# A change to a kernel

A Trainium2 kernel in raw Bass. Each change is traced through the code before it is run; then its result is given, and at the end why.

## The inputs

From the reference program:

~~~python
kernel_name = 'mk_gnn_preln_d1_gnn_r8_c4ee98'
_drawn_inputs = setup_inputs
def setup_inputs(seed: int=0):
    np.random.seed(seed)
    _w = jnp.asarray
    def _rec_inputs():
        import jax
        import jax.numpy as jnp
        _gk = jax.random.key(seed)
        x = -0.000202 + 1 * jax.random.normal(jax.random.fold_in(_gk, 1), (6250, 128), jnp.float32)
        src = jax.random.randint(jax.random.fold_in(_gk, 2), (200000,), 0, 6250, jnp.int32)
        dst = jnp.minimum((6250 * jax.random.uniform(jax.random.fold_in(_gk, 3), (200000,)) ** 2.0).astype(jnp.int32), 49999)
        _o = jnp.argsort(dst, stable=True)
        src = src[_o]
        dst = dst[_o]
        edge_attr_4 = -0.000107899 + 1.00008 * jax.random.normal(jax.random.fold_in(_gk, 11), (200000, 4), jnp.float32)
        edge_attr_8 = jax.random.uniform(jax.random.fold_in(_gk, 12), (200000, 8), jnp.float32, 0.0, 1)
        return (x, src, dst, edge_attr_4, edge_attr_8)
    x, src, dst, edge_attr_4, edge_attr_8 = _rec_inputs()
    def _L0_gnn_setup():
        import jax, jax.numpy as jnp
        import numpy as np
        MUL = 32
        N_NODES = 6250
        N_EDGES = 100000
        R3 = np.sqrt(3.0).astype(np.float32)
        key = jax.random.key(seed)
        ks = jax.random.split(key, 12)
        inp = {}
        inp['node_feats'] = jax.random.normal(ks[0], (N_NODES, 4 * MUL), dtype=jnp.float32)
        inp['edge_attrs'] = jax.random.normal(ks[1], (N_EDGES, 4), dtype=jnp.float32)
        inp['edge_feats'] = jax.random.uniform(ks[2], (N_EDGES, 8), dtype=jnp.float32)
        inp['edge_index'] = jax.random.randint(ks[3], (2, N_EDGES), 0, N_NODES)
        inp['W_up_s'] = jax.random.normal(ks[4], (MUL, MUL), dtype=jnp.float32)
        inp['W_up_v'] = jax.random.normal(ks[5], (MUL, MUL), dtype=jnp.float32)
        inp['A1'] = jax.random.normal(ks[6], (8, 64), dtype=jnp.float32) / np.sqrt(8.0)
        inp['b1'] = jnp.zeros((64,), dtype=jnp.float32)
        inp['A2'] = jax.random.normal(ks[7], (64, 64), dtype=jnp.float32) / np.sqrt(64.0)
        inp['b2'] = jnp.zeros((64,), dtype=jnp.float32)
        inp['A3'] = jax.random.normal(ks[8], (64, 4 * MUL), dtype=jnp.float32) * (10.0 * np.sqrt(6.0 / (64 + 4 * MUL)))
        inp['W_out_s'] = jax.random.normal(ks[9], (2 * MUL, MUL), dtype=jnp.float32)
        inp['W_out_v'] = jax.random.normal(ks[10], (2 * MUL, MUL), dtype=jnp.float32)
        return inp
    _L0_gnn_all = _L0_gnn_setup()
    _L0_gnn_in = {k: v for k, v in _L0_gnn_all.items() if k in ('W_up_s', 'W_up_v', 'A1', 'b1', 'A2', 'b2', 'A3', 'W_out_s', 'W_out_v')}
    del _L0_gnn_all
    return {'x': x, 'src': src, 'dst': dst, 'edge_attr_4': edge_attr_4, 'edge_attr_8': edge_attr_8, 'L0_gnn_W_up_s': _L0_gnn_in['W_up_s'], 'L0_gnn_W_up_v': _L0_gnn_in['W_up_v'], 'L0_gnn_A1': _L0_gnn_in['A1'], 'L0_gnn_b1': _L0_gnn_in['b1'], 'L0_gnn_A2': _L0_gnn_in['A2'], 'L0_gnn_b2': _L0_gnn_in['b2'], 'L0_gnn_A3': _L0_gnn_in['A3'], 'L0_gnn_W_out_s': _L0_gnn_in['W_out_s'], 'L0_gnn_W_out_v': _L0_gnn_in['W_out_v']}
def setup_inputs(seed=0):
    import zlib
    import numpy as np
    out = dict(_drawn_inputs(seed))
    spreads = {'L0_gnn_b1': (0.0, 0.1), 'L0_gnn_b2': (0.0, 0.1)}
    factors = {}
    for name, (base, spread) in spreads.items():
        noise = np.random.default_rng([zlib.crc32(name.encode()), seed]).standard_normal(out[name].shape)
        drawn = base * np.exp(spread * noise) if base else spread * noise
        out[name] = jnp.asarray(drawn.astype(out[name].dtype))
    for name, factor in factors.items():
        out[name] = (out[name] * factor).astype(out[name].dtype)
    return out
~~~

## The kernel

This version passes the check below. Parts that the changes do not touch are left out, as marked.

~~~python
from contextlib import ExitStack
import numpy as np
import concourse.bass as bass
from concourse import mybir
F32, I32 = mybir.dt.float32, mybir.dt.int32
ALU, ACT, AX = mybir.AluOpType, mybir.ActivationFunctionType, mybir.AxisListType
P = 128
MUL = 32
F = 4 * MUL
HID = 64
EF = 8
N_NODES, N_EDGES = 6250, 200000
NT = -(-N_NODES // P)
NPAD = NT * P
CT = 7
NCH = NT // CT
PIECES = [(0, 4), (4, 3)]
GROUP = 2 * P
QT = 4
QUADS = 4
OW = QT
TILES = QT * QUADS
BLOCK = TILES * P
BODY = 2
QB = BODY * QUADS
NJ = -(-N_EDGES // (BLOCK * BODY))
NB = NJ * BODY
NW = NB * BLOCK // GROUP
HT = TILES // 2
EPAD = NB * BLOCK
W = 32
GP = 112
XW = NPAD + W
MAX_ROUNDS = NPAD // W + 1
PICK_SLOT = QT * QB - 1
PICK_STEPS = 6
PICK_BLOCKS = [NT * c // PICK_STEPS for c in range(PICK_STEPS + 1)]
SLOTS = 2
MSG_SLOTS = 4
HOT_SLOTS = 4
OCTS = QB // 2
CH = 2 * F
WINDOW_LAG = 2 * OW
EPS = 1e-5
MLP_HALF = HT * P // 2
MLP_WEIGHT_LOADS = 2 * 5
OUT_WEIGHT_LOADS = 2 + 3 * 2
OCT_EDGES = 2 * QT * P
LAST_EDGES = N_EDGES - (NJ - 1) * BODY * BLOCK
MSG_CREDIT = QB
SCATTER_CREDIT = MSG_SLOTS
W_CREDIT = QB
SUMS_CREDIT = 2
TURN_CREDIT = 2
OUT_CREDIT = 2
ADD_CREDIT = 2 * OW
SRC_CREDIT = 16
PICKED_CREDIT = 1
HALF_CREDIT = 2
def quad_tiles(p):
    o, half = divmod(p, 2)
    begins = [o * OCT_EDGES + w * GROUP + half * P for w in range(OW)]
    return sum(b < LAST_EDGES for b in begins)
def quad_gathers(p):
    return QT - 1 if QT * (p + 1) - 1 == PICK_SLOT else QT
def gnn_layer_kernel(nc, x, xT, src, dst, dst_groups, picks, attr, efT, Wus, Wuv, A1, b1, A2, b2, A3, Wos, Wov, outT):
    table = nc.dram_tensor("node_table", (NPAD, F), F32, kind="Internal").ap()
    starts_dram = nc.dram_tensor("window_starts", (1, NW), F32, kind="Internal").ap()
    spans_dram = nc.dram_tensor("window_spans", (1, NW), F32, kind="Internal").ap()
    ctx = ExitStack()
    with ctx:
        def sb(name, shape, dt=F32):
            return ctx.enter_context(nc.sbuf_tensor(name, shape, dt))
        def pb(name, shape):
            return ctx.enter_context(nc.psum_tensor(name, shape, F32))
        def sem(name):
            return ctx.enter_context(nc.semaphore(name))
# ... lines 78 to 82 left out
        a3_bd = sb("a3_bd", [2 * HID, 2 * F])
        b1_sb = sb("b1_sb", [2 * HID, 1])
        b2_sb = sb("b2_sb", [2 * HID, 1])
# ... lines 86 to 106 left out
        scaled_eps = sb("scaled_eps", [P, 1])
        std = sb("std", [P, NT])
        rstd = sb("rstd", [P, NT])
        rows = sb("rows", [P, QT * QB, F])
        msgs = sb("msgs", [P, MSG_SLOTS, QT, 2, F])
        onehot = sb("onehot", [P, HOT_SLOTS, HT, 4, W])
        rel = sb("rel", [P, HT])
        sums = sb("sums", [P, 2, CH + F])
        sums_t = sb("sums_t", [P, 2, 2, P])
        h1 = sb("h1", [2 * HID, 2, MLP_HALF])
        h2 = sb("h2", [2 * HID, BODY, 2, MLP_HALF])
        ef_in = sb("ef_in", [2 * EF, BODY, 2 * MLP_HALF])
        attr_in = sb("attr_in", [P, BODY, TILES * 4])
        dst_in = sb("dst_in", [P, BODY, TILES], I32)
        picks_in = sb("picks_in", [P, P], I32)
        node_i = sb("node_i", [P, NT], I32)
        src_in = sb("src_in", [P, BODY, TILES], I32)
        x_sb = sb("x_sb", [P, NT, F])
# ... lines 125 to 129 left out
        ps2 = pb("ps2", [P, 1, 512])
# ... lines 131 to 159 left out
        table_stored = sem("table_stored")
# ... lines 161 to 166 left out
        round_step = sem("round_step")
        ef_loaded = [sem(f"ef_loaded{b}") for b in range(BODY)]
        attr_loaded = [sem(f"attr_loaded{b}") for b in range(BODY)]
        src_loaded = [sem(f"src_loaded{b}") for b in range(BODY)]
        gathered = [sem(f"gathered{p}") for p in range(QB)]
        src_again = sem("src_again")
        picks_loaded = sem("picks_loaded")
        pick_ready = sem("pick_ready")
        pick_used = sem("pick_used")
        picked = sem("picked")
        slots_claimed = sem("slots_claimed")
        l1_done = sem("l1_done")
        h1_ready = sem("h1_ready")
        l2_done = sem("l2_done")
        h2_ready = sem("h2_ready")
        w_ready = sem("w_ready")
        msgs_ready = sem("msgs_ready")
        rel_ready = sem("rel_ready")
        eq_ready = sem("eq_ready")
        onehot_ready = sem("onehot_ready")
        scatter_done = sem("scatter_done")
        sums_copied = sem("sums_copied")
        sums_turned = sem("sums_turned")
        turned_copied = sem("turned_copied")
        out_ready = sem("out_ready")
        window_added = sem("window_added")
        out_stored = sem("out_stored")
        round_sems = [round_step, *ef_loaded, *attr_loaded, *src_loaded, *gathered, src_again, picks_loaded, pick_ready, pick_used, picked, slots_claimed, l1_done, h1_ready, l2_done,
                      h2_ready, w_ready, msgs_ready, rel_ready, eq_ready, onehot_ready, scatter_done, sums_copied, sums_turned, turned_copied, out_ready,
                      window_added]
        with nc.Block() as block:
# ... lines 198 to 412 left out
        with nc.Fori(0, rounds):
            with nc.Block() as block:
                @block.sync
                def _(sp):
                    def load_ef(j, b):
                        sp.dma_start(ef_in[:, b, :], efT[bass.ds(j * BODY + b, 1), :, :].rearrange("a p n -> (a p) n")
                                     ).then_inc(ef_loaded[b], 16)
                    def load_attr(j, b):
                        n = bass.ds(j * BODY + b, 1)
                        sp.dma_start(attr_in[:, b, :], attr[n, :, :].rearrange("a p n -> (a p) n")).then_inc(attr_loaded[b], 16)
                        sp.dma_start(dst_in[:, b, :], dst[n, :, :].rearrange("a p n -> (a p) n")).then_inc(attr_loaded[b], 16)
                    def load_src(j, b):
                        sp.dma_start(src_in[:, b, :], src[bass.ds(j * BODY + b, 1), :, :].rearrange("a p n -> (a p) n")
                                     ).then_inc(src_loaded[b], 16)
                    def load_picks(j):
                        sp.dma_start(picks_in[:, :], picks[bass.ds(j, 1), :].broadcast_to([P, P])).then_inc(picks_loaded, 16)
                    load_picks(0)
                    for b in range(BODY):
                        sp.sem_inc(src_loaded[b], SRC_CREDIT)
                    for b in range(BODY):
                        load_ef(0, b)
                        load_attr(0, b)
                    sp.wait_ge(pick_ready, PICK_STEPS)
                    load_picks(1)
                    with sp.Fori(0, NJ - 1) as j:
                        for b in range(BODY):
                            last_quad = b * QUADS + QUADS - 1
                            sp.wait_ge(gathered[last_quad], j * 16 * quad_gathers(last_quad) + 16 * quad_gathers(last_quad))
                            load_src(j + 1, b)
                            sp.wait_ge(l1_done, j * 2 * BODY + 2 * b + 2)
                            load_ef(j + 1, b)
                            sp.wait_ge(onehot_ready, j * 2 * BODY + 2 * b + 2)
                            load_attr(j + 1, b)
                        sp.wait_ge(pick_ready, j * PICK_STEPS + 2 * PICK_STEPS)
                        load_picks(j + 2)
                    for p in range(QB):
                        sp.wait_ge(gathered[p], (NJ - 1) * 16 * quad_gathers(p) + 16 * quad_tiles(p))
                    for b in range(BODY):
# ... lines 451 to 453 left out
                def _(pool):
                    pool.wait_ge(table_stored, 16 * NCH * len(PIECES))
                    def gather(j, p, tiles=QT):
# ... lines 457 to 461 left out
                        for t in range(tiles):
                            at = QT * k + t
                            pool.indirect_dma_start(
                                out=rows[:, QT * p + t, :], out_offset=None, in_=table,
                                in_offset=bass.IndirectOffsetOnAxis(ap=src_in[:, b, at:at + 1], axis=0),
                            ).then_inc(gathered[p], 16)
                    with pool.Fori(0, NJ - 1) as j:
                        for p in range(QB):
                            gather(j, p, quad_gathers(p))
                    for p in range(QB):
                        gather(NJ - 1, p, quad_tiles(p))
                    for p in range(QB):
                        pool.wait_ge(gathered[p], (NJ - 1) * 16 * quad_gathers(p) + 16 * quad_tiles(p))
                    pool.dma_reset()
                @block.scalar
                def _(act):
# ... lines 478 to 481 left out
                    def silu_1(j, o):
                        m = j * OCTS + o
                        act.wait_ge(l1_done, m + 1)
                        act.wait_ge(l2_done, m + 1)
                        act.activation(h1[:, o % 2, :], ps1[:, 0, :], ACT.Silu, bias=b1_sb[:, 0:1]).then_inc(h1_ready, 1)
                    def silu_2(j, o):
                        m = j * OCTS + o
                        b, h = divmod(o, 2)
                        act.wait_ge(l2_done, m + 1 + HALF_CREDIT)
                        act.wait_ge(w_ready, j * QB + 2 * o + 2)
                        act.activation(h2[:, b, h, :], ps2[:, 0, :], ACT.Silu, bias=b2_sb[:, 0:1]).then_inc(h2_ready, 1)
                    def copy_sums(j, o, picks=True):
                        act.wait_ge(scatter_done, j * QB + 2 * o + 2 + SCATTER_CREDIT)
                        act.wait_ge(sums_turned, j * OCTS + o + 1)
                        cols = CH + F if picks and o < PICK_STEPS // 2 else CH
                        if cols > CH:
                            act.wait_ge(picked, j * 2 + (1 if o == 2 else 0) + PICKED_CREDIT)
                        act.activation(sums[:, o % 2, 0:cols], pss[:, o % 2, 0:cols], ACT.Copy).then_inc(sums_copied, 1)
                    def copy_turned(j, o):
                        act.wait_ge(sums_turned, j * OCTS + o + 1 + TURN_CREDIT)
                        act.wait_ge(out_ready, j * OCTS + o + 1)
                        act.activation(sums_t[:, o % 2], pst.rearrange("p (k n) -> p k n", k=2),
                                       ACT.Copy).then_inc(turned_copied, 1)
                    def iteration(j, first=False, last=False):
                        for o in range(OCTS):
                            ahead = (j, o + 2) if o + 2 < OCTS else (j + 1, o + 2 - OCTS)
                            before = not (first and o == 0)
                            if before:
                                copy_sums(j, o - 1, not last)
                            if not (last and o + 2 >= OCTS):
                                silu_1(*ahead)
                            if before:
                                copy_turned(j, o - 1)
                            if not (last and o + 2 >= OCTS):
                                silu_2(*ahead)
                    for o in range(2):
                        silu_1(0, o)
# ... lines 519 to 521 left out
                    with act.Fori(1, NJ - 1) as j:
                        iteration(j)
                    iteration(NJ - 1, last=True)
                    copy_sums(NJ - 1, OCTS - 1, False)
                    copy_turned(NJ - 1, OCTS - 1)
                @block.vector
                def _(dve):
                    dve.sem_inc(msgs_ready, MSG_CREDIT)
# ... lines 530 to 544 left out
                            start_now[:, bass.ds(j * 2 * QB + g * OW, OW)].unsqueeze(1).broadcast_to([P, 2, OW]),
                            ALU.subtract).then_inc(rel_ready, 1)
                    def equal(j, g):
                        dve.wait_ge(rel_ready, j * 4 + g + 1)
                        dve.tensor_tensor(eq, iota_ps.unsqueeze(1).broadcast_to([P, HT, W]),
                                          rel[:, :].unsqueeze(2).broadcast_to([P, HT, W]),
                                          ALU.is_equal).then_inc(eq_ready, 1)
                    def scale(j, g):
                        b, h = divmod(g, 2)
                        dve.wait_ge(eq_ready, j * 4 + g + 1)
                        dve.tensor_tensor(
                            onehot[:, g, :, :, :],
                            eq.unsqueeze(2).broadcast_to([P, HT, 4, W]),
                            attr_in[:, b, h * 4 * HT:(h + 1) * 4 * HT].rearrange("p (t c) -> p t c", c=4)
                            .unsqueeze(3).broadcast_to([P, HT, 4, W]),
                            ALU.mult).then_inc(onehot_ready, 1)
                    def pick_blocks(j, c):
                        if c == 0:
                            dve.wait_ge(picks_loaded, j * 16 + 16)
                        n = slice(PICK_BLOCKS[c], PICK_BLOCKS[c + 1])
                        nt = PICK_BLOCKS[c + 1] - PICK_BLOCKS[c]
                        dve.tensor_tensor(pick[:, n, :], picks_in[:, :].unsqueeze(1).broadcast_to([P, nt, P]),
                                          node_ps[:, n].unsqueeze(2).broadcast_to([P, nt, P]),
                                          ALU.is_equal).then_inc(pick_ready, 1)
                    def place_picked(j, n):
                        dve.wait_ge(sums_copied, j * OCTS + 2 + n + SUMS_CREDIT)
                        dve.wait_ge(picked, j * 2 + n + PICKED_CREDIT)
                        so_far = rows[:, PICK_SLOT, :] if n else sums[:, 1, CH:CH + F]
                        dve.tensor_tensor(rows[:, PICK_SLOT, :], so_far, sums[:, 0, CH:CH + F],
                                          ALU.add).then_inc(picked, 1)
                        if n:
                            dve.wait_ge(picked, j * 2 + 2 + PICKED_CREDIT)
                    def messages(j, p, tiles):
                        dve.wait_ge(gathered[p], j * 16 * quad_gathers(p) + 16 * tiles)
                        dve.wait_ge(w_ready, j * QB + p + 1 + W_CREDIT)
                        dve.wait_ge(scatter_done, j * QB + p + 1)
                        g = rows[:, QT * p:QT * (p + 1), :].rearrange("p t (c u) -> p t c u", c=4)
                        m = msgs[:, p % MSG_SLOTS].rearrange("p t k (c u) -> p t k c u", c=4)
                        w = psw[:, p % SLOTS]
                        dve.tensor_tensor(m[:, :, :, 0, :], g[:, :, 0, :].unsqueeze(2).broadcast_to([P, QT, 2, MUL]),
# ... lines 585 to 589 left out
                    def add_window(j, n):
                        o, i = divmod(n, OW)
                        (start,) = nc.values_load_multi_w_load_instructions(
                            start_at[0:1, bass.ds(j * 2 * QB + n, 1)], engines=[mybir.EngineType.DVE],
                            min_val=0, max_val=NPAD,
                            skip_runtime_bounds_check_because="the round's first steps clamp the starts")[1]
                        if i == 0:
                            dve.wait_ge(out_ready, j * OCTS + o + 1 + OUT_CREDIT)
                        dve.wait_ge(window_added, j * 2 * QB + n + ADD_CREDIT)
                        at = xT_sb[:, bass.ds(start, W)]
                        dve.tensor_tensor(at, at, pso[:, i * W:(i + 1) * W], ALU.add).then_inc(window_added, 1)
                    def iteration(j, first=False, last=False):
                        for p in range(QB):
                            g = p // 2 + 1
                            ahead = (j + g // 4, g % 4) if not (last and 2 * g >= QB) else None
                            n = 2 * p - WINDOW_LAG
                            if p % 2 == 0 and not (first and n < 0):
                                for i in range(OW):
                                    add_window(j, n + i)
                            if not last and p in (QB - 3, QB - 1):
                                place_picked(j, (p - QB + 3) // 2)
                            messages(j, p, quad_tiles(p) if last else quad_gathers(p))
                            if not last and 1 <= p <= PICK_STEPS:
                                dve.wait_ge(pick_used, j * PICK_STEPS + p)
                                pick_blocks(j + 1, p - 1)
                            if ahead and p % 2 == 0:
                                relative(*ahead)
                                equal(*ahead)
                            elif ahead:
                                scale(*ahead)
# ... lines 620 to 625 left out
                    with dve.Fori(1, NJ - 1) as j:
                        iteration(j)
                    iteration(NJ - 1, last=True)
                    for n in range(2 * QB - WINDOW_LAG, 2 * QB):
                        add_window(NJ - 1, n)
                @block.tensor
                def _(pe):
# ... lines 633 to 648 left out
                    def layer_3(j, p):
                        o, half = divmod(p, 2)
                        b, h = divmod(o, 2)
                        pe.wait_ge(h2_ready, j * OCTS + o + 1 + HALF_CREDIT)
                        pe.wait_ge(msgs_ready, j * QB + p - 1 + MSG_CREDIT)
                        for i in range(2):
                            last = nc.tensor.matmul(
                                psw[:, p % SLOTS, 2 * i:2 * i + 2].rearrange("p b c d e -> p (b c d e)"),
                                h2[:, b, h, (2 * half + i) * P:(2 * half + i + 1) * P], a3_bd[:, :], start=True, stop=True)
                        last.then_inc(w_ready, 1)
                    def scatter(j, p):
                        o, half = divmod(p, 2)
# ... lines 661 to 664 left out
                        for c in range(4):
                            for w in range(OW):
# ... lines 667 to 670 left out
                                else:
                                    moving = m[:, 1, :].rearrange("p (k u) -> p k u", k=4)[:, 0:c + 1:c, :]
                                    to = acc.rearrange("p (k u) -> p k u", k=8)[:, 3 + c:8:4 - c, :]
                                last = nc.tensor.matmul(to, onehot[:, o, QT * half + w, c, :], moving,
                                                        start=(half == 0 and c == 0), stop=(half == 1 and c == 3),
                                                        skip_group_check=True)
                        last.then_inc(scatter_done, 1)
                    def pick_rows(j, p):
                        pe.wait_ge(pick_ready, j * PICK_STEPS + p + 1)
                        o = p // 2
                        for t in range(PICK_BLOCKS[p], PICK_BLOCKS[p + 1]):
                            last = nc.tensor.matmul(pss[:, o % 2, CH:CH + F], pick[:, t, :], tab_sb[:, t, :],
                                                    start=False, stop=(p % 2 == 1 and t == PICK_BLOCKS[p + 1] - 1),
                                                    skip_group_check=True)
                        last.then_inc(pick_used, 1)
                    def turn(j, o):
                        pe.wait_ge(sums_copied, j * OCTS + o + 1 + SUMS_CREDIT)
                        pe.wait_ge(window_added, j * 2 * QB + OW * o + ADD_CREDIT)
                        pe.wait_ge(turned_copied, j * OCTS + o + TURN_CREDIT)
                        for k in range(2):
                            last = nc.tensor.transpose(pst[:, k * P:(k + 1) * P], sums[:, o % 2, k * P:(k + 1) * P],
                                                       identity[:, :])
                        last.then_inc(sums_turned, 1)
                    def project(j, o):
                        pe.wait_ge(turned_copied, j * OCTS + o + 1 + TURN_CREDIT)
                        for k in range(2):
                            last = nc.tensor.matmul(pso, w_out[:, k, :], sums_t[:, o % 2, k, :],
                                                    start=(k == 0), stop=(k == 1))
                        last.then_inc(out_ready, 1)
                    def iteration(j, first=False, last=False):
                        for p in range(QB):
                            o, half = divmod(p, 2)
                            ahead = (j, o + 2) if o + 2 < OCTS else (j + 1, o + 2 - OCTS)
                            if p + 1 < QB:
                                layer_3(j, p + 1)
                            elif not last:
                                layer_3(j + 1, 0)
                            if half == 1 and not (first and o == 0):
                                project(j, o - 1)
                            if not (last and o + 2 >= OCTS):
                                (layer_1, layer_2)[half](*ahead)
                            if half == 0 and not (first and o == 0):
                                turn(j, o - 1)
                            if half == 0:
                                scatter(j, p)
                            if not last and p < PICK_STEPS:
                                pick_rows(j, p)
                            if half == 1:
                                scatter(j, p)
# ... lines 720 to 725 left out
                    with pe.Fori(1, NJ - 1) as j:
                        iteration(j)
                    iteration(NJ - 1, last=True)
                    turn(NJ - 1, OCTS - 1)
                    project(NJ - 1, OCTS - 1)
            first_sem, last_sem = round_sems[0].num, round_sems[-1].num
            assert last_sem - first_sem == len(round_sems) - 1
            nc.all_engine_barrier(sems_to_clear=range(first_sem, last_sem + 1))
        with nc.Block() as block:
            @block.sync
            def _(sp):
                sp.dma_start(outT, xT_sb[:, 0:NPAD]).then_inc(out_stored, 16)
                sp.wait_ge(out_stored, 16)
FEATURES = np.concatenate([np.arange(MUL)] + [MUL + 3 * np.arange(MUL) + i for i in range(3)])
WEIGHT_COLUMNS = np.concatenate([MUL * k + np.arange(MUL) for k in (0, 2, 1, 3)])
def kernel(x, src, dst, edge_attr_4, edge_attr_8, L0_gnn_W_up_s, L0_gnn_W_up_v, L0_gnn_A1, L0_gnn_b1, L0_gnn_A2,
# ... lines 742 to 744 left out
    x, src, dst = np.asarray(x), np.asarray(src), np.asarray(dst)
    attr, ef = np.asarray(edge_attr_4), np.asarray(edge_attr_8)
    pad = EPAD - N_EDGES
    x_pad = np.pad(x, ((0, NPAD - N_NODES), (0, 0)))
    dst_pad = np.pad(dst, (0, pad), mode="edge")
    octs = lambda a: a.reshape(NB, OCTS // BODY, OW, 2, P, -1).transpose(0, 1, 3, 2, 4, 5)
    tiles = lambda a: np.ascontiguousarray(octs(a).reshape(NB, TILES, P, -1).transpose(0, 2, 1, 3).reshape(NB, P, -1))
    senders = tiles(np.pad(src, (0, pad)))
    picks = senders.reshape(NJ, BODY, P, TILES)[:, PICK_SLOT // TILES, :, PICK_SLOT % TILES]
    arrays = {
        "x": x_pad,
        "xT": np.ascontiguousarray(x_pad[:, FEATURES].T),
        "src": senders,
        "picks": np.pad(picks, ((0, 1), (0, 0))),
        "dst": tiles(dst_pad),
        "dst_groups": dst_pad.reshape(GP, NW // GP, GROUP),
        "attr": tiles(np.pad(attr, ((0, pad), (0, 0)))),
        "efT": np.ascontiguousarray(octs(np.pad(ef, ((0, pad), (0, 0)))).reshape(NB, TILES // 2, 2, P, EF)
                                    .transpose(0, 2, 4, 1, 3).reshape(NB, 2 * EF, BLOCK // 2)),
        "Wus": np.asarray(L0_gnn_W_up_s),
        "Wuv": np.asarray(L0_gnn_W_up_v),
        "A1": np.asarray(L0_gnn_A1),
# ... lines 767 to 774 left out
    args = {n: nc.dram_tensor(f"in_{n}", a.shape, mybir.dt.from_np(a.dtype), kind="ExternalInput").ap()
            for n, a in arrays.items()}
    outT = nc.dram_tensor("out_T", (F, NPAD), F32, kind="ExternalOutput").ap()
# ... lines 778 to 784 left out
~~~

## The check

Each version is built for the chip and then run in the instruction-level simulator with its race detector on. The run must end, and the outputs must be finite and agree with the reference within bounds. A version can fail by a data race, a semaphore race, a deadlock, NaN or inf, wrong values, a read of memory that it has not written, or a refusal by the build. The simulator fills memory that was never written with NaN and refuses most reads of bytes that still belong to an earlier tile.

## Change 1, to the kernel above

~~~diff
--- before.py
+++ after.py
@@ -21,18 +21,26 @@
 OW = QT
 TILES = QT * QUADS
 BLOCK = TILES * P
-BODY = 2
+BODY = 4
 QB = BODY * QUADS
-NJ = -(-N_EDGES // (BLOCK * BODY))
-NB = NJ * BODY
+NB = -(-N_EDGES // (BLOCK * 2)) * 2
+NJ = -(-NB // BODY)
+NBP = NJ * BODY
+LAST_QUADS = (NB - (NJ - 1) * BODY) * QUADS
+LAST_OCTS = LAST_QUADS // 2
+RING = 2 * QUADS
+HBUF = 2
 NW = NB * BLOCK // GROUP
 HT = TILES // 2
-EPAD = NB * BLOCK
+EPAD = NBP * BLOCK
 W = 32
 GP = 112
 XW = NPAD + W
 MAX_ROUNDS = NPAD // W + 1
-PICK_SLOT = QT * QB - 1
+PICK_SLOT = QT * RING - 1
+SINGLE_SLOT = PICK_SLOT + 1
+SINGLE_PART = P // BODY
+PICKS = QB // RING
 PICK_STEPS = 6
 PICK_BLOCKS = [NT * c // PICK_STEPS for c in range(PICK_STEPS + 1)]
 SLOTS = 2
@@ -47,9 +55,9 @@
 OUT_WEIGHT_LOADS = 2 + 3 * 2
 OCT_EDGES = 2 * QT * P
 LAST_EDGES = N_EDGES - (NJ - 1) * BODY * BLOCK
-MSG_CREDIT = QB
+MSG_CREDIT = RING
 SCATTER_CREDIT = MSG_SLOTS
-W_CREDIT = QB
+W_CREDIT = RING
 SUMS_CREDIT = 2
 TURN_CREDIT = 2
 OUT_CREDIT = 2
@@ -62,8 +70,12 @@
     begins = [o * OCT_EDGES + w * GROUP + half * P for w in range(OW)]
     return sum(b < LAST_EDGES for b in begins)
 def quad_gathers(p):
-    return QT - 1 if QT * (p + 1) - 1 == PICK_SLOT else QT
-def gnn_layer_kernel(nc, x, xT, src, dst, dst_groups, picks, attr, efT, Wus, Wuv, A1, b1, A2, b2, A3, Wos, Wov, outT):
+    if p == QB - 1:
+        return QT - 2
+    return QT - 1 if p % RING == RING - 1 else QT
+def quad_slot(p):
+    return QT * (p % RING) + (1 if p == QB - 1 else 0)
+def gnn_layer_kernel(nc, x, xT, src, dst, dst_groups, picks, singles, attr, efT, Wus, Wuv, A1, b1, A2, b2, A3, Wos, Wov, outT):
     table = nc.dram_tensor("node_table", (NPAD, F), F32, kind="Internal").ap()
     starts_dram = nc.dram_tensor("window_starts", (1, NW), F32, kind="Internal").ap()
     spans_dram = nc.dram_tensor("window_spans", (1, NW), F32, kind="Internal").ap()
@@ -107,17 +119,18 @@
         scaled_eps = sb("scaled_eps", [P, 1])
         std = sb("std", [P, NT])
         rstd = sb("rstd", [P, NT])
-        rows = sb("rows", [P, QT * QB, F])
+        rows = sb("rows", [P, SINGLE_SLOT + 1, F])
         msgs = sb("msgs", [P, MSG_SLOTS, QT, 2, F])
         onehot = sb("onehot", [P, HOT_SLOTS, HT, 4, W])
         rel = sb("rel", [P, HT])
         sums = sb("sums", [P, 2, CH + F])
         sums_t = sb("sums_t", [P, 2, 2, P])
         h1 = sb("h1", [2 * HID, 2, MLP_HALF])
-        h2 = sb("h2", [2 * HID, BODY, 2, MLP_HALF])
+        h2 = sb("h2", [2 * HID, HBUF, 2, MLP_HALF])
         ef_in = sb("ef_in", [2 * EF, BODY, 2 * MLP_HALF])
         attr_in = sb("attr_in", [P, BODY, TILES * 4])
         dst_in = sb("dst_in", [P, BODY, TILES], I32)
+        list_in = sb("list_in", [1, P], I32)
         picks_in = sb("picks_in", [P, P], I32)
         node_i = sb("node_i", [P, NT], I32)
         src_in = sb("src_in", [P, BODY, TILES], I32)
@@ -170,6 +183,9 @@
         src_loaded = [sem(f"src_loaded{b}") for b in range(BODY)]
         gathered = [sem(f"gathered{p}") for p in range(QB)]
         src_again = sem("src_again")
+        list_loaded = sem("list_loaded")
+        singles_claimed = sem("singles_claimed")
+        singles_gathered = [sem(f"singles_gathered{b}") for b in range(BODY)]
         picks_loaded = sem("picks_loaded")
         pick_ready = sem("pick_ready")
         pick_used = sem("pick_used")
@@ -191,7 +207,7 @@
         out_ready = sem("out_ready")
         window_added = sem("window_added")
         out_stored = sem("out_stored")
-        round_sems = [round_step, *ef_loaded, *attr_loaded, *src_loaded, *gathered, src_again, picks_loaded, pick_ready, pick_used, picked, slots_claimed, l1_done, h1_ready, l2_done,
+        round_sems = [round_step, *ef_loaded, *attr_loaded, *src_loaded, *gathered, src_again, list_loaded, singles_claimed, *singles_gathered, picks_loaded, pick_ready, pick_used, picked, slots_claimed, l1_done, h1_ready, l2_done,
                       h2_ready, w_ready, msgs_ready, rel_ready, eq_ready, onehot_ready, scatter_done, sums_copied, sums_turned, turned_copied, out_ready,
                       window_added]
         with nc.Block() as block:
@@ -424,8 +440,35 @@
                     def load_src(j, b):
                         sp.dma_start(src_in[:, b, :], src[bass.ds(j * BODY + b, 1), :, :].rearrange("a p n -> (a p) n")
                                      ).then_inc(src_loaded[b], 16)
+                    def load_list(j):
+                        sp.dma_start(list_in[:, :], singles[bass.ds(j, 1), :]).then_inc(list_loaded, 16)
+                    def claim_singles(j):
+                        sp.wait_ge(list_loaded, j * 16 + 16)
+                        sp.sem_inc(singles_claimed, 1)
+                        sp.wait_ge(msgs_ready, j * QB + MSG_CREDIT)
+                        sp.sem_inc(singles_claimed, 1)
+                    def gather_singles(b):
+                        e0 = b * SINGLE_PART
+                        nodes = nc.values_load_multi_w_load_instructions(
+                            list_in[0:1, e0:e0 + SINGLE_PART], engines=[mybir.EngineType.SP], min_val=0, max_val=NPAD - 1,
+                            skip_runtime_bounds_check_because="the senders are node numbers")[1]
+                        for e, node in enumerate(nodes, e0):
+                            sp.dma_start(rows[e:e + 1, SINGLE_SLOT, :], table[bass.ds(node, 1), :]
+                                         ).then_inc(singles_gathered[b], 16)
+                    def load_block(j, b):
+                        last_quad = b * QUADS + QUADS - 1
+                        sp.wait_ge(gathered[last_quad], j * 16 * quad_gathers(last_quad) + 16 * quad_gathers(last_quad))
+                        load_src(j + 1, b)
+                        sp.wait_ge(l1_done, j * OCTS + 2 * b + 2)
+                        load_ef(j + 1, b)
+                        sp.wait_ge(onehot_ready, j * OCTS + 2 * b + 2)
+                        load_attr(j + 1, b)
+                    def next_picks(j, i):
+                        sp.wait_ge(pick_ready, (j * PICKS + i + 2) * PICK_STEPS)
+                        load_picks(j * PICKS + i + 2)
                     def load_picks(j):
                         sp.dma_start(picks_in[:, :], picks[bass.ds(j, 1), :].broadcast_to([P, P])).then_inc(picks_loaded, 16)
+                    load_list(0)
                     load_picks(0)
                     for b in range(BODY):
                         sp.sem_inc(src_loaded[b], SRC_CREDIT)
@@ -434,17 +477,19 @@
                         load_attr(0, b)
                     sp.wait_ge(pick_ready, PICK_STEPS)
                     load_picks(1)
+                    sp.wait_ge(table_stored, 16 * NCH * len(PIECES))
                     with sp.Fori(0, NJ - 1) as j:
+                        claim_singles(j)
                         for b in range(BODY):
-                            last_quad = b * QUADS + QUADS - 1
-                            sp.wait_ge(gathered[last_quad], j * 16 * quad_gathers(last_quad) + 16 * quad_gathers(last_quad))
-                            load_src(j + 1, b)
-                            sp.wait_ge(l1_done, j * 2 * BODY + 2 * b + 2)
-                            load_ef(j + 1, b)
-                            sp.wait_ge(onehot_ready, j * 2 * BODY + 2 * b + 2)
-                            load_attr(j + 1, b)
-                        sp.wait_ge(pick_ready, j * PICK_STEPS + 2 * PICK_STEPS)
-                        load_picks(j + 2)
+                            gather_singles(b)
+                            if b == BODY - 1:
+                                load_list(j + 1)
+                            if b > 0:
+                                load_block(j, b - 1)
+                            if b == RING // QUADS:
+                                next_picks(j, 0)
+                        load_block(j, BODY - 1)
+                        next_picks(j, 1)
                     for p in range(QB):
                         sp.wait_ge(gathered[p], (NJ - 1) * 16 * quad_gathers(p) + 16 * quad_tiles(p))
                     for b in range(BODY):
@@ -462,13 +507,13 @@
                         for t in range(tiles):
                             at = QT * k + t
                             pool.indirect_dma_start(
-                                out=rows[:, QT * p + t, :], out_offset=None, in_=table,
+                                out=rows[:, quad_slot(p) + t, :], out_offset=None, in_=table,
                                 in_offset=bass.IndirectOffsetOnAxis(ap=src_in[:, b, at:at + 1], axis=0),
                             ).then_inc(gathered[p], 16)
                     with pool.Fori(0, NJ - 1) as j:
                         for p in range(QB):
                             gather(j, p, quad_gathers(p))
-                    for p in range(QB):
+                    for p in range(LAST_QUADS):
                         gather(NJ - 1, p, quad_tiles(p))
                     for p in range(QB):
                         pool.wait_ge(gathered[p], (NJ - 1) * 16 * quad_gathers(p) + 16 * quad_tiles(p))
@@ -489,13 +534,14 @@
                         b, h = divmod(o, 2)
                         act.wait_ge(l2_done, m + 1 + HALF_CREDIT)
                         act.wait_ge(w_ready, j * QB + 2 * o + 2)
-                        act.activation(h2[:, b, h, :], ps2[:, 0, :], ACT.Silu, bias=b2_sb[:, 0:1]).then_inc(h2_ready, 1)
+                        act.activation(h2[:, b % HBUF, h, :], ps2[:, 0, :], ACT.Silu, bias=b2_sb[:, 0:1]).then_inc(h2_ready, 1)
                     def copy_sums(j, o, picks=True):
                         act.wait_ge(scatter_done, j * QB + 2 * o + 2 + SCATTER_CREDIT)
                         act.wait_ge(sums_turned, j * OCTS + o + 1)
-                        cols = CH + F if picks and o < PICK_STEPS // 2 else CH
+                        k = o % (RING // 2)
+                        cols = CH + F if picks and k < PICK_STEPS // 2 else CH
                         if cols > CH:
-                            act.wait_ge(picked, j * 2 + (1 if o == 2 else 0) + PICKED_CREDIT)
+                            act.wait_ge(picked, (j * PICKS + o // (RING // 2)) * 2 + (1 if k == 2 else 0) + PICKED_CREDIT)
                         act.activation(sums[:, o % 2, 0:cols], pss[:, o % 2, 0:cols], ACT.Copy).then_inc(sums_copied, 1)
                     def copy_turned(j, o):
                         act.wait_ge(sums_turned, j * OCTS + o + 1 + TURN_CREDIT)
@@ -503,16 +549,16 @@
                         act.activation(sums_t[:, o % 2], pst.rearrange("p (k n) -> p k n", k=2),
                                        ACT.Copy).then_inc(turned_copied, 1)
                     def iteration(j, first=False, last=False):
-                        for o in range(OCTS):
+                        for o in range(LAST_OCTS if last else OCTS):
                             ahead = (j, o + 2) if o + 2 < OCTS else (j + 1, o + 2 - OCTS)
                             before = not (first and o == 0)
                             if before:
                                 copy_sums(j, o - 1, not last)
-                            if not (last and o + 2 >= OCTS):
+                            if not (last and o + 2 >= LAST_OCTS):
                                 silu_1(*ahead)
                             if before:
                                 copy_turned(j, o - 1)
-                            if not (last and o + 2 >= OCTS):
+                            if not (last and o + 2 >= LAST_OCTS):
                                 silu_2(*ahead)
                     for o in range(2):
                         silu_1(0, o)
@@ -522,8 +568,8 @@
                     with act.Fori(1, NJ - 1) as j:
                         iteration(j)
                     iteration(NJ - 1, last=True)
-                    copy_sums(NJ - 1, OCTS - 1, False)
-                    copy_turned(NJ - 1, OCTS - 1)
+                    copy_sums(NJ - 1, LAST_OCTS - 1, False)
+                    copy_turned(NJ - 1, LAST_OCTS - 1)
                 @block.vector
                 def _(dve):
                     dve.sem_inc(msgs_ready, MSG_CREDIT)
@@ -545,15 +591,15 @@
                             start_now[:, bass.ds(j * 2 * QB + g * OW, OW)].unsqueeze(1).broadcast_to([P, 2, OW]),
                             ALU.subtract).then_inc(rel_ready, 1)
                     def equal(j, g):
-                        dve.wait_ge(rel_ready, j * 4 + g + 1)
+                        dve.wait_ge(rel_ready, j * OCTS + g + 1)
                         dve.tensor_tensor(eq, iota_ps.unsqueeze(1).broadcast_to([P, HT, W]),
                                           rel[:, :].unsqueeze(2).broadcast_to([P, HT, W]),
                                           ALU.is_equal).then_inc(eq_ready, 1)
                     def scale(j, g):
                         b, h = divmod(g, 2)
-                        dve.wait_ge(eq_ready, j * 4 + g + 1)
+                        dve.wait_ge(eq_ready, j * OCTS + g + 1)
                         dve.tensor_tensor(
-                            onehot[:, g, :, :, :],
+                            onehot[:, g % HOT_SLOTS, :, :, :],
                             eq.unsqueeze(2).broadcast_to([P, HT, 4, W]),
                             attr_in[:, b, h * 4 * HT:(h + 1) * 4 * HT].rearrange("p (t c) -> p t c", c=4)
                             .unsqueeze(3).broadcast_to([P, HT, 4, W]),
@@ -566,19 +612,22 @@
                         dve.tensor_tensor(pick[:, n, :], picks_in[:, :].unsqueeze(1).broadcast_to([P, nt, P]),
                                           node_ps[:, n].unsqueeze(2).broadcast_to([P, nt, P]),
                                           ALU.is_equal).then_inc(pick_ready, 1)
-                    def place_picked(j, n):
-                        dve.wait_ge(sums_copied, j * OCTS + 2 + n + SUMS_CREDIT)
-                        dve.wait_ge(picked, j * 2 + n + PICKED_CREDIT)
+                    def place_picked(j, i, n):
+                        dve.wait_ge(sums_copied, j * OCTS + i * RING // 2 + 2 + n + SUMS_CREDIT)
+                        dve.wait_ge(picked, (j * PICKS + i) * 2 + n + PICKED_CREDIT)
                         so_far = rows[:, PICK_SLOT, :] if n else sums[:, 1, CH:CH + F]
                         dve.tensor_tensor(rows[:, PICK_SLOT, :], so_far, sums[:, 0, CH:CH + F],
                                           ALU.add).then_inc(picked, 1)
                         if n:
-                            dve.wait_ge(picked, j * 2 + 2 + PICKED_CREDIT)
-                    def messages(j, p, tiles):
+                            dve.wait_ge(picked, (j * PICKS + i) * 2 + 2 + PICKED_CREDIT)
+                    def messages(j, p, tiles, singles):
                         dve.wait_ge(gathered[p], j * 16 * quad_gathers(p) + 16 * tiles)
+                        if singles:
+                            for b in range(BODY):
+                                dve.wait_ge(singles_gathered[b], j * 16 * SINGLE_PART + 16 * SINGLE_PART)
                         dve.wait_ge(w_ready, j * QB + p + 1 + W_CREDIT)
                         dve.wait_ge(scatter_done, j * QB + p + 1)
-                        g = rows[:, QT * p:QT * (p + 1), :].rearrange("p t (c u) -> p t c u", c=4)
+                        g = rows[:, quad_slot(p):quad_slot(p) + QT, :].rearrange("p t (c u) -> p t c u", c=4)
                         m = msgs[:, p % MSG_SLOTS].rearrange("p t k (c u) -> p t k c u", c=4)
                         w = psw[:, p % SLOTS]
                         dve.tensor_tensor(m[:, :, :, 0, :], g[:, :, 0, :].unsqueeze(2).broadcast_to([P, QT, 2, MUL]),
@@ -599,19 +648,20 @@
                         at = xT_sb[:, bass.ds(start, W)]
                         dve.tensor_tensor(at, at, pso[:, i * W:(i + 1) * W], ALU.add).then_inc(window_added, 1)
                     def iteration(j, first=False, last=False):
-                        for p in range(QB):
+                        for p in range(LAST_QUADS if last else QB):
                             g = p // 2 + 1
-                            ahead = (j + g // 4, g % 4) if not (last and 2 * g >= QB) else None
+                            half, r = divmod(p, RING)
+                            ahead = (j + g // OCTS, g % OCTS) if not (last and 2 * g >= LAST_QUADS) else None
                             n = 2 * p - WINDOW_LAG
                             if p % 2 == 0 and not (first and n < 0):
                                 for i in range(OW):
                                     add_window(j, n + i)
-                            if not last and p in (QB - 3, QB - 1):
-                                place_picked(j, (p - QB + 3) // 2)
-                            messages(j, p, quad_tiles(p) if last else quad_gathers(p))
-                            if not last and 1 <= p <= PICK_STEPS:
-                                dve.wait_ge(pick_used, j * PICK_STEPS + p)
-                                pick_blocks(j + 1, p - 1)
+                            if not last and r in (RING - 3, RING - 1):
+                                place_picked(j, half, (r - RING + 3) // 2)
+                            messages(j, p, quad_tiles(p) if last else quad_gathers(p), not last and p == QB - 1)
+                            if not last and 1 <= r <= PICK_STEPS:
+                                dve.wait_ge(pick_used, (j * PICKS + half) * PICK_STEPS + r)
+                                pick_blocks(j * PICKS + half + 1, r - 1)
                             if ahead and p % 2 == 0:
                                 relative(*ahead)
                                 equal(*ahead)
@@ -626,7 +676,7 @@
                     with dve.Fori(1, NJ - 1) as j:
                         iteration(j)
                     iteration(NJ - 1, last=True)
-                    for n in range(2 * QB - WINDOW_LAG, 2 * QB):
+                    for n in range(2 * LAST_QUADS - WINDOW_LAG, 2 * LAST_QUADS):
                         add_window(NJ - 1, n)
                 @block.tensor
                 def _(pe):
@@ -654,7 +704,7 @@
                         for i in range(2):
                             last = nc.tensor.matmul(
                                 psw[:, p % SLOTS, 2 * i:2 * i + 2].rearrange("p b c d e -> p (b c d e)"),
-                                h2[:, b, h, (2 * half + i) * P:(2 * half + i + 1) * P], a3_bd[:, :], start=True, stop=True)
+                                h2[:, b % HBUF, h, (2 * half + i) * P:(2 * half + i + 1) * P], a3_bd[:, :], start=True, stop=True)
                         last.then_inc(w_ready, 1)
                     def scatter(j, p):
                         o, half = divmod(p, 2)
@@ -671,16 +721,17 @@
                                 else:
                                     moving = m[:, 1, :].rearrange("p (k u) -> p k u", k=4)[:, 0:c + 1:c, :]
                                     to = acc.rearrange("p (k u) -> p k u", k=8)[:, 3 + c:8:4 - c, :]
-                                last = nc.tensor.matmul(to, onehot[:, o, QT * half + w, c, :], moving,
+                                last = nc.tensor.matmul(to, onehot[:, o % HOT_SLOTS, QT * half + w, c, :], moving,
                                                         start=(half == 0 and c == 0), stop=(half == 1 and c == 3),
                                                         skip_group_check=True)
                         last.then_inc(scatter_done, 1)
                     def pick_rows(j, p):
-                        pe.wait_ge(pick_ready, j * PICK_STEPS + p + 1)
+                        i, r = divmod(p, RING)
+                        pe.wait_ge(pick_ready, (j * PICKS + i) * PICK_STEPS + r + 1)
                         o = p // 2
-                        for t in range(PICK_BLOCKS[p], PICK_BLOCKS[p + 1]):
+                        for t in range(PICK_BLOCKS[r], PICK_BLOCKS[r + 1]):
                             last = nc.tensor.matmul(pss[:, o % 2, CH:CH + F], pick[:, t, :], tab_sb[:, t, :],
-                                                    start=False, stop=(p % 2 == 1 and t == PICK_BLOCKS[p + 1] - 1),
+                                                    start=False, stop=(r % 2 == 1 and t == PICK_BLOCKS[r + 1] - 1),
                                                     skip_group_check=True)
                         last.then_inc(pick_used, 1)
                     def turn(j, o):
@@ -698,22 +749,22 @@
                                                     start=(k == 0), stop=(k == 1))
                         last.then_inc(out_ready, 1)
                     def iteration(j, first=False, last=False):
-                        for p in range(QB):
+                        for p in range(LAST_QUADS if last else QB):
                             o, half = divmod(p, 2)
                             ahead = (j, o + 2) if o + 2 < OCTS else (j + 1, o + 2 - OCTS)
-                            if p + 1 < QB:
+                            if p + 1 < (LAST_QUADS if last else QB):
                                 layer_3(j, p + 1)
                             elif not last:
                                 layer_3(j + 1, 0)
                             if half == 1 and not (first and o == 0):
                                 project(j, o - 1)
-                            if not (last and o + 2 >= OCTS):
+                            if not (last and o + 2 >= LAST_OCTS):
                                 (layer_1, layer_2)[half](*ahead)
                             if half == 0 and not (first and o == 0):
                                 turn(j, o - 1)
                             if half == 0:
                                 scatter(j, p)
-                            if not last and p < PICK_STEPS:
+                            if not last and p % RING < PICK_STEPS:
                                 pick_rows(j, p)
                             if half == 1:
                                 scatter(j, p)
@@ -726,8 +777,8 @@
                     with pe.Fori(1, NJ - 1) as j:
                         iteration(j)
                     iteration(NJ - 1, last=True)
-                    turn(NJ - 1, OCTS - 1)
-                    project(NJ - 1, OCTS - 1)
+                    turn(NJ - 1, LAST_OCTS - 1)
+                    project(NJ - 1, LAST_OCTS - 1)
             first_sem, last_sem = round_sems[0].num, round_sems[-1].num
             assert last_sem - first_sem == len(round_sems) - 1
             nc.all_engine_barrier(sems_to_clear=range(first_sem, last_sem + 1))
@@ -747,20 +798,22 @@
     pad = EPAD - N_EDGES
     x_pad = np.pad(x, ((0, NPAD - N_NODES), (0, 0)))
     dst_pad = np.pad(dst, (0, pad), mode="edge")
-    octs = lambda a: a.reshape(NB, OCTS // BODY, OW, 2, P, -1).transpose(0, 1, 3, 2, 4, 5)
-    tiles = lambda a: np.ascontiguousarray(octs(a).reshape(NB, TILES, P, -1).transpose(0, 2, 1, 3).reshape(NB, P, -1))
+    octs = lambda a: a.reshape(NBP, OCTS // BODY, OW, 2, P, -1).transpose(0, 1, 3, 2, 4, 5)
+    tiles = lambda a: np.ascontiguousarray(octs(a).reshape(NBP, TILES, P, -1).transpose(0, 2, 1, 3).reshape(NBP, P, -1))
     senders = tiles(np.pad(src, (0, pad)))
-    picks = senders.reshape(NJ, BODY, P, TILES)[:, PICK_SLOT // TILES, :, PICK_SLOT % TILES]
+    by_quad = senders.reshape(NJ, BODY, P, QUADS, QT).transpose(0, 1, 3, 4, 2).reshape(NJ, QB, QT, P)
+    picks = np.stack([by_quad[:, RING - 1, QT - 1], by_quad[:, QB - 1, QT - 2]], axis=1).reshape(NJ * PICKS, P)
     arrays = {
         "x": x_pad,
         "xT": np.ascontiguousarray(x_pad[:, FEATURES].T),
         "src": senders,
-        "picks": np.pad(picks, ((0, 1), (0, 0))),
+        "picks": picks,
+        "singles": np.ascontiguousarray(by_quad[:, QB - 1, QT - 1]),
         "dst": tiles(dst_pad),
-        "dst_groups": dst_pad.reshape(GP, NW // GP, GROUP),
+        "dst_groups": dst_pad[:NB * BLOCK].reshape(GP, NW // GP, GROUP),
         "attr": tiles(np.pad(attr, ((0, pad), (0, 0)))),
-        "efT": np.ascontiguousarray(octs(np.pad(ef, ((0, pad), (0, 0)))).reshape(NB, TILES // 2, 2, P, EF)
-                                    .transpose(0, 2, 4, 1, 3).reshape(NB, 2 * EF, BLOCK // 2)),
+        "efT": np.ascontiguousarray(octs(np.pad(ef, ((0, pad), (0, 0)))).reshape(NBP, TILES // 2, 2, P, EF)
+                                    .transpose(0, 2, 4, 1, 3).reshape(NBP, 2 * EF, BLOCK // 2)),
         "Wus": np.asarray(L0_gnn_W_up_s),
         "Wuv": np.asarray(L0_gnn_W_up_v),
         "A1": np.asarray(L0_gnn_A1),
~~~

### Trace

1. Hunks in order.
- Constants: BODY=4, QB=16, OCTS=8, NB=98, NJ=25, NBP=100, LAST_QUADS=8, LAST_OCTS=4, RING=8, NW=784, PICK_SLOT=31, SINGLE_SLOT=32, SINGLE_PART=32, PICKS=2.
- MSG_CREDIT=W_CREDIT=8.
- `quad_gathers`, new `quad_slot`, new argument `singles`.
- `rows` 33 slots, `h2` with HBUF, `list_in`; `ef_in`, `attr_in`, `dst_in`, `src_in` double.
- Semaphores `list_loaded`, `singles_claimed`, `singles_gathered`, all in `round_sems`.
- SP helpers: `load_list`, `claim_singles`, `gather_singles`, `load_block`, `next_picks`.
- SP loop rewritten, `table_stored` wait.
- Pool: `quad_slot`, LAST_QUADS tail.
- ACT: `b % HBUF`, `copy_sums` pick counts, LAST_OCTS bounds.
- DVE: OCTS counts, `g % HOT_SLOTS`, `place_picked`, `messages`, iteration.
- PE: `b % HBUF`, `o % HOT_SLOTS`, `pick_rows`, bounds.
- Host: NBP layout, `picks`, `singles`.

2. Left out: the heads of `gather`, `relative`, `scatter`, all of `layer_1`, `layer_2`, the credit increments and the SP tail. The diff has context gaps there, so they are unchanged; their constants are not guessed at.

3. Constants. Before the change NJ=49, NB=98, QB=8, OCTS=4. NB, NW and the credits keep their values. LAST_EDGES = 200000 − 24·8192 = 3392, and before 200000 − 48·4096 = 3392. `quad_tiles`: p=0: 4, p=1: 4, p=2: 4, p=3: begins 1152..1920, 4; p=4,5: 4; p=6: begins 3072, 3328, 2; p=7: 3200, 1; p≥8: 0. The final waits for p≥8 equal 24·16·quad_gathers(p), which the loop reaches. In the tail, slots 29..31 hold earlier finite rows and padded `attr` is zero.

4. Is the `rows` ring protected? Quad p and p+8 now share slots. `MSG_CREDIT` went from QB to RING, so a wait of the form j·QB+p+1 on `msgs_ready` would mean quad p−8 is finished. The wait itself is in the hidden head of `gather` and cannot be confirmed. Quad 15 reads slots 29..32: gathers fill 29 and 30, `place_picked(j,1,·)` fills 31, singles fill 32. Gathers into 29, 30 follow quad 7's read (28..31), which is the p−8 relation. Quad 7 of the next trip follows quad 15 likewise.

5. Slot 31 reuse. `place_picked(j,1,0)` at p=13 overwrites slot 31, read by `messages(j,7)`. Before, the same distance (p=7 to next p=5) held. `messages(j,11)` waits `scatter_done` ≥ j·16+12, which with credit 4 is scatter of quad 7, itself a consumer of those messages. The write is therefore behind the read.

6. Singles slot. Write: `sp.dma_start(rows[e:e + 1, SINGLE_SLOT, :], ...)`. Before it: `sp.wait_ge(msgs_ready, j * QB + MSG_CREDIT)`: j=0 needs 8 (credit only); j=1 needs 24, that is 16 quads done including quad 15 of trip 0. Read: `singles_gathered[b]` ≥ 512·(j+1), exactly 32 DMAs × 16 per trip. All DMAs on that semaphore are counted in full, so the partial-count hazard that the Trainium skill (DMA: Bandwidth & Descriptors) warns of does not apply. The `table` read is behind the new `table_stored` wait.

7. Can trip j+1's increments of `singles_gathered[b]` meet the DVE wait of trip j? They are issued only after `msgs_ready` shows quad 15 of trip j done, and that comes after the wait. The two `sem_inc(singles_claimed, 1)` lines place an SP update after each wait; nobody waits on that semaphore and the barrier clears it.

8. `list_in`. First write `load_list(0)`, read after `list_loaded` ≥ 16. Is `load_list(j + 1)` ordered after the register loads of `gather_singles(3)`? No semaphore stands between them. The loads put values into SP registers, and the 32 DMAs issued next need those registers for their addresses, so they cannot be issued before the loads return; `load_list` follows them on the same sequencer. Loads for b=0..2 precede by the same argument. Whether the detector accepts this is something the Trainium skill does not say. `load_list(24)` at j=23 is in bounds (25 rows); the printed lines show no wait for it, nor did they for the last `load_picks` before. The increment for j+1 is issued after the wait for j on the same engine.

9. Registers. 32 values are loaded at once on SP, four times per body. The register budget is not stated in the Trainium skill; a build refusal cannot be derived or excluded.

10. Picks counts. Each set i gives 6 `pick_ready`. Set s = 2j+half: `pick_blocks(s+1, r-1)` waits `pick_used` ≥ 6s+r and `picks_loaded` ≥ 16(s+1)+16. `next_picks(j,i)` waits `pick_ready` ≥ 6(s+2), all reads of set s+1, then loads s+2. Largest index 23·2+1+2 = 49 of 50 rows. `copy_sums(j,-1)`: k = 3, cols=CH. `copy_sums` for o=4,5,6 waits `picked` (2j+1)·2+{0,0,1}+1. `place_picked(j,1,0)` waits `sums_copied` j·8+4+2+2, copies up to o=5; n=1 up to o=6. This is the earlier pattern with j replaced by s.

11. Deadlock through SP order? Trip j order: singles 0, singles 1, `load_block(j,0)`, singles 2, `load_block(j,1)`, `next_picks(j,0)`, singles 3, `load_block(j,2)`, `load_block(j,3)`, `next_picks(j,1)`.
- `load_block(j,1)` needs `gathered[7]`, l1 and onehot of octs ≤3; all come from first-half work.
- `next_picks(j,0)` needs DVE p=6; DVE p=9 then needs that load. No cycle.
- `load_block(j,2)` needs quad 11 gathered (messages ≤3), octs ≤5.
- `load_block(j,3)` needs `gathered[15]` (messages 7), `l1_done` j·8+8 (PE p=10), onehot oct 7 (DVE p=13). Singles were all issued earlier, and quad 15's messages are not required.
- `next_picks(j,1)` needs DVE p=14, where `relative(j+1,0)` reads block 0, already loaded.
- `claim_singles(j+1)` needs quad 15 done; PE's `layer_1(j+1,0..1)` uses ef block 0, loaded. The chain completes.
`load_src(j+1,0)` waits only `gathered[3]`, as before for the last quad of a block.

12. Rings `h2` and `onehot`. `silu_2` waits `w_ready` j·16+2o+2; with credit 8 that is quad 2(o−4)+1, the last reader of the same `h2` slot. `scale(j,g)` overwrites oct g−4's slot at p=2g−1, after `messages` waited for scatter of quad 2g−5, past 2g−7. `equal` and `scale` changed `j * 4` to `j * OCTS`; `relative` was left unchanged, and a literal 4 there would be a fault, but it is not printed.

13. Host layout. `by_quad[j, p, t]` is tile b·16+k·4+t. Quad 7: tile 3 picked, slot 31. Quad 15: tiles 0,1 gathered to 29,30, tile 2 picked to 31, tile 3 singles to 32, matching `quad_slot(15)+t`. Windows: 24·32+16 = 784 = NW; 784/112 = 7.

14. Space. Growth per partition: `ef_in` +8192 B, `attr_in` +512, `rows` +512, `list_in` +512, `dst_in`, `src_in` +128 each, about 10 KiB. The total cannot be formed. Semaphores grow by 6+8+6 = 20.

15. Weighing. No printed line yields a certain fault. The possible ones, in order of meeting: build refusal over SP registers or space, the unsemaphored overwrite of `list_in`, and unchanged hidden waits. The riskiest new access is the SP write into `rows[:, SINGLE_SLOT]`, closed by `sp.wait_ge(msgs_ready, j * QB + MSG_CREDIT)` and the `singles_gathered` waits. The forecast is a pass, with moderate confidence.

Verdict before the run: it passes the check (chance of passing: 57 in 100).

### Result

The version failed with a data race.

~~~text
RaceCondition: Single-core race (core 0)
WRITE(src_in) without proper synchronization with prior op WRITE(src_in) that updates src_loaded2 to 400, but this WRITE only waited on src_loaded2 >= 384. Both are SDMA packets (numbered per (queue, engine) ring, over the whole run, in the order their producers registered them): prior is packets on HWDGE queue of SP (qSPDynamicHW) engines 0,1,2,3,4,5,6,7,8,9,10,11,12,13,14,15 (#3572 on engine 0); current is packets on HWDGE queue of SP (qSPDynamicHW) engines 0,1,2,3,4,5,6,7,8,9,10,11,12,13,14,15 (#3583 on engine 0): same ring (engine 0), but no packet from #3572 up to (not including) #3583 ca [cut]
Prior Instruction I-1612 :  SP DMACopy out=[dt.int32@src_in_set+32:[[64, 128], [1, 16]], R64[SP_bcreg0_lo:SP_bcreg0_hi]] in=[dt.int32@in_src_set:R[SP_tmp_1610][[16, 128], [1, 16]], R64[SP_bcreg0_lo:SP_bcreg0_hi]] queue=qSPDynamicHW mode=Copy oob_is_err=True cce_op=AluOpType.bypass single_packet=False ant_dge_precooked=True  update:S[src_loaded2]+=16
Current Instruction I-1685 :  SP DMACopy out=[dt.int32@src_in_set+32:[[64, 128], [1, 16]]] in=[dt.int32@in_src_set+4096:[[16, 128], [1, 16]]] queue=qSPDynamicHW mode=Copy oob_is_err=True cce_op=AluOpType.bypass single_packet=False ant_dge_precooked=True  update:S[src_again]+=16
~~~

## Trying a fix

The prior write is `load_src(24, 2)`: `SRC_CREDIT` 16 plus 24 loads of 16 brings `src_loaded2` to 400. The current write adds to `src_again`, likely from the left-out SP tail. The wait for 384 is likely that of `gather` at j=23, reaching SP through `gathered`. Before the change, every block was gathered in the last trip. Now `for p in range(LAST_QUADS)` stops after block 1, so the last loads of blocks 2 and 3 have no reader, and one ring does not order writes. The ring sentence is cut. SP must wait for the full counts before the tail's reload. The same slip touches `ef_loaded` (400), `attr_loaded` (800) and `list_loaded` (400, waited to 384). `picks_loaded` (800) has no printed full wait either. One place after the `gathered` waits serves all.

~~~diff
--- before.py
+++ after.py
@@ -493,4 +493,10 @@
                     for p in range(QB):
                         sp.wait_ge(gathered[p], (NJ - 1) * 16 * quad_gathers(p) + 16 * quad_tiles(p))
+                    sp.wait_ge(list_loaded, NJ * 16)
+                    sp.wait_ge(picks_loaded, NJ * PICKS * 16)
+                    for b in range(BODY):
+                        sp.wait_ge(src_loaded[b], (NJ - 1) * 16 + SRC_CREDIT)
+                        sp.wait_ge(ef_loaded[b], NJ * 16)
+                        sp.wait_ge(attr_loaded[b], NJ * 32)
                     for b in range(BODY):
                         sp.dma_start(src_in[:, b, :], src[b, :, :]).then_inc(src_again, 16)
~~~

SP then reloads `src_in` only after `src_loaded[b]` is at 400, the last of its increments. Each new wait equals a total formed from printed increments, issued earlier by SP, so it can be met and needs no other engine. No memory is added. What remains is the work after this point: the shortened last trip on the other engines, the semaphore clear, a possible second round and the output values. The loop trips before the tail raised no earlier message, which favours a pass. Chance of passing: 82 in 100.

The patched version passed the check.

The run confirms that the full-count waits clear the reported race; the patched version was not run on a chip. The patch cures the fault and keeps the change. SP's tail gives up starting its reloads while final loads are in flight. For `src_in` alone, the wait could stand anywhere between the loop and the reload. The waits on `list_loaded`, `picks_loaded`, `ef_loaded` and `attr_loaded` are not proven one by one. The reader of 384 stands in left-out lines and is marked likely; the `src_again` line is printed in the context of the patch.

## Why change 1 failed

The rule comes from the Trainium skill (DMA: Bandwidth & Descriptors): on one ring a later descriptor may finish writing before an earlier one, and a wait for the full completion count orders them.

In the passing kernel the `gathered[p]` waits with nonzero `quad_tiles(p)` likely implied each final load, through the hidden head of `gather`. For p = 8..11 `quad_tiles(p)` is now 0, so they cover only trip 23 gathers.

On a chip nothing guarantees the order. If the padding load landed last, block 2 would hold zero senders instead of the `src_again` data.

The trace in hindsight. Step 3 came closest: "The final waits for p≥8 equal 24·16·quad_gathers(p), which the loop reaches." It tested these waits for reachability only, not for what they order. Step 11 examined `load_block(j,2)` and `load_block(j,3)` for deadlock and never ran them at j=23. The printed name `src_again` and the tail's `for b in range(BODY):` pointed to a later write of `src_in`.

Step 8 dismissed the unawaited `load_list(24)` with "nor did they for the last `load_picks` before", an appeal to the old code. The patched version waits for both loads. It keeps the unsemaphored overwrite of `list_in` and the 32 register loads, so neither of those was a fault in the check. Step 15 called the SP write into `rows[:, SINGLE_SLOT]` the riskiest new access. The patched version keeps that write unchanged, and the list of possible faults in step 15 does not name `src_in`.

To carry over. When a change makes the last trip shorter than the loop body, list every prefetch DMA the final loop trip issues and find the wait on its full completion count. Buffers the short trip skips lose the wait their reader supplied, and a later write to them then races unless another wait that shows the load complete comes before it.
